# A change to a kernel

A Trainium2 kernel in Tile. Each change is traced through the code before it is run; then its result is given, and at the end why.

## The kernel

This version passes the check below. Parts that the changes do not touch are left out, as marked.

~~~python
from contextlib import ExitStack
import concourse.bass as bass
import concourse.tile as tile
from concourse import mybir
from concourse.bass import ds
from concourse.masks import make_identity
from concourse._compat import with_exitstack
F32 = mybir.dt.float32
F32R = mybir.dt.float32r
BF16 = mybir.dt.bfloat16
F8 = mybir.dt.float8e4
I32 = mybir.dt.int32
I16 = mybir.dt.int16
AF = mybir.ActivationFunctionType
OP = mybir.AluOpType
AX = mybir.AxisListType
PSUM = bass.MemoryType.PSUM
DRAM = bass.MemoryType.DRAM
DVE = mybir.EngineType.DVE
POOL = mybir.EngineType.Pool
PE = mybir.EngineType.PE
ACT = mybir.EngineType.Activation
SLOPE = 0.2
EPS = 1e-5
# ... lines 25 to 37 stand in the diff
    tc: tile.TileContext,
    x, src, dst,
    W1, a_src1, a_dst1, b1, g1, be1, Wr1, br1,
    W2, a_src2, a_dst2, b2, g2, be2, Wr2, br2,
    out,
):
    pool = ctx.enter_context(tc.tile_pool(name="flag", bufs=1))
    flag = pool.tile([1, 1], I32, name="flag")
    in_order(tc, x, src, dst, W1, a_src1, a_dst1, b1, g1, be1, Wr1, br1,
             W2, a_src2, a_dst2, b2, g2, be2, Wr2, br2, out, flag)
# ... lines 48 to 59 left out
):
    nc = tc.nc
    N, D = x.shape
    E = src.shape[0]
    H, C1 = a_src1.shape
    HC = H * C1
    C2 = W2.shape[1]
    P = 128
    NB = -(-N // P)
    LAST = N - (NB - 1) * P
    Q = 125
    F = E // Q
    NK1, NK2 = D // 128, HC // 128
# ... lines 73 to 83 stand in the diff
        return min(GB * P, N - gi * GB * P)
    def tiles_of(b):
        return J if b < NB - 1 else JL
    const = ctx.enter_context(tc.tile_pool(name="const", bufs=1))
    dram = ctx.enter_context(tc.tile_pool(name="dram", bufs=1, space=DRAM))
    table1 = dram.tile([N, HC], F32, name="table1")
    table2 = dram.tile([N, C2], F32, name="table2")
    h0T_d = dram.tile([NG, 128, NK1, GB * P], F32, name="h0T_d")
# ... lines 92 to 104 stand in the diff
    ident_b = const.tile([128, 128], BF16, name="ident_b")
    nc.vector.tensor_copy(ident_b, ident)
    ones_r = const.tile([2, P], F32R, name="ones_r")
    nc.vector.tensor_scalar(ones_r, ident[0:2, :P], 0.0, 1.0, op0=OP.mult, op1=OP.add)
    eps = const.tile([128, 1], F32, name="eps")
    nc.vector.memset(eps, EPS)
    iota_i = const.tile([128, 128], I32, name="iota_i")
    nc.gpsimd.iota(iota_i, pattern=[[1, 128]], base=0, channel_multiplier=0)
    iota_f = const.tile([128, 128], F32, name="iota_f")
    nc.vector.tensor_copy(iota_f, iota_i)
    node_i = const.tile([128, 1], I32, name="node_i")
# ... lines 116 to 122 stand in the diff
    at_last = const.tile([128, NB], I32, name="at_last")
    quarter_i = const.tile([128, 1], I32, name="quarter_i")
    nc.vector.tensor_scalar(quarter_i, node_i, 5, None, op0=OP.logical_shift_right)
    quarter_f = const.tile([128, 1], F32, name="quarter_f")
    nc.vector.tensor_copy(quarter_f, quarter_i)
    mine = const.tile([128, 4], BF16, name="mine")
    nc.vector.tensor_scalar(mine, iota_f[:, :4], quarter_f, None, op0=OP.is_equal)
    asad1 = const.tile([P, NB, 2 * H], F32, name="asad1")
    asad2 = const.tile([P, NB, 2], F32, name="asad2")
    for t in (asad1, asad2):
        nc.gpsimd.memset(t[:, NB - 1, :], 0.0)
    mark = const.tile([128, 1], F32, name="mark")
    flag_f = const.tile([1, 1], F32, name="flag_f")
    def bcast(vec, n, parts=P):
        return bass.AP(tensor=vec.tensor, offset=vec.offset, ap=[[0, parts], [1, n]])
# ... lines 138 to 151 left out
    def split_biases(pool):
# ... lines 153 to 160 left out
        nc.vector.tensor_sub(lo, v, hi.bitcast(F32))
        for i, t in enumerate((hi, lo)):
            nc.sync.dma_start(parts_d[i, :].rearrange("(p c) -> p c", p=128), t.bitcast(F32))
    def bias_rows(pool, name):
# ... lines 165 to 172 stand in the diff
        ti = pool.tile(shape, I32, name=name + "i")
        nc.vector.tensor_copy(ti, t)
        q = pool.tile(shape, F32, name=name + "q")
        nc.vector.tensor_copy(q, ti)
        nc.vector.scalar_tensor_tensor(t, q, -float(by), v, op0=OP.mult, op1=OP.add)
        up = pool.tile(shape, F32, name=name + "u")
        nc.vector.tensor_scalar(up, t, float(by), None, op0=OP.is_ge)
        nc.vector.tensor_add(q, q, up)
        nc.vector.tensor_scalar(up, t, 0.0, None, op0=OP.is_lt)
        nc.vector.tensor_sub(q, q, up)
        nc.vector.scalar_tensor_tensor(t, q, -float(by), v, op0=OP.mult, op1=OP.add)
        return q, t
    def edge_list(ep, pe):
        d_i = ep.tile([Q, F + 1], I32, name="d_i")
        nc.sync.dma_start(d_i[:, :F], dst.rearrange("(p f) -> p f", f=F))
        nc.sync.dma_start(d_i[:Q - 1, F:], dst.rearrange("(p f) -> p f", f=F)[1:, 0:1])
        end = ep.tile([1, 1], I32, name="end")
        nc.vector.memset(end, -1)
# ... lines 191 to 291 stand in the diff
                yield
            for t, to in ((k16, rel_s), (s16, idx_s)):
                tf = ep.tile([NB, S], F32, tag="tf", name="tf")
                nc.vector.tensor_copy(tf, t)
                yield
                pt = pe.tile([128, 512], F32, name="pe")
                for j in range(J):
                    nc.tensor.transpose(pt[:, j * NB:(j + 1) * NB], tf[:, j * 128:(j + 1) * 128], ident[:NB, :NB])
                for _ in range(3):
                    yield
                nc.vector.tensor_copy(to.rearrange("p (b j) -> p j b", j=J),
                                      pt[:, :J * NB].rearrange("p (j b) -> p j b", b=NB))
            hi_i = ep.tile([128, NB * J], I32, name="hi_i")
            nc.vector.tensor_scalar(hi_i, idx_s, P.bit_length() - 1, None, op0=OP.logical_shift_right)
            for o, e, j in CLASSES:
# ... lines 307 to 353 stand in the diff
        nc.vector.scalar_tensor_tensor(p, iota_f[:, :NB], float(J), p, op0=OP.mult, op1=OP.add)
        nc.vector.tensor_copy(at_last, p)
    def folded(tmp, heads, cols, a_s, a_d, q):
        t = tmp.tile([128, 4, heads * cols], F32, name="ab")
        for i, a in enumerate((a_s, a_d)):
            q.dma_start(t[:, i, :], bcast(a, heads * cols, 128))
        return [t[:, i, :] for i in range(4)]
    def fold(abs_, w, nk, heads, cols, to):
        for h in range(heads):
            cs = slice(h * cols, (h + 1) * cols)
            for k in range(nk):
                for m in range(2):
                    nc.vector.scalar_tensor_tensor(abs_[2 + m][:, cs], w[:, k, cs], 1.0, abs_[m][:, cs],
                                                   op0=OP.mult, op1=OP.mult,
                                                   accum_out=to[:, k, m * heads + h:m * heads + h + 1])
# ... lines 369 to 371 left out
        P = z.shape[0]
# ... lines 373 to 377 left out
        for _ in range(apart):
# ... lines 379 to 381 left out
        for _ in range(apart // 2 + 1):
# ... lines 383 to 386 left out
    def parts_of(pool, v, n, name):
        part = pool.tile([P, 3, n], BF16, name=name, bufs=1)
# ... lines 389 to 394 left out
    def window(pool, b):
        t = pool.tile([128, WIN], I16, name="near", bufs=3)
        for q in range(4):
            o = b * S + 512 * q
            nc.sync.dma_start(t[32 * q:32 * q + 32], rel16_d[o:o + WIN][None, :].to_broadcast([32, WIN]))
        return t
    def one_hot(pool, list_, n, name, bufs=3):
        oh = pool.tile([128, n], BF16, name=name, bufs=bufs)
        nc.vector.tensor_scalar(oh, list_, node_f, None, op0=OP.is_equal)
        return oh
    def by_quarter(t, v, n, heads):
        for i in range(3):
            nc.vector.tensor_tensor(t[:, :, :, i, :], v(i)[:, :, None, :].to_broadcast([P, n, 4, 2 * heads]),
# ... lines 408 to 420 stand in the diff
        for j0 in range(0, J, G):
            n = min(G, J - j0)
            pq = pp.tile([128, 512], F32, name="pq", bufs=nq)
            q = pq[:, :n * heads * NB].rearrange("p (j h b) -> p j h b", h=heads, b=NB)
            for j in range(n):
                o = POS.index(j0 + j) * 128
# ... lines 427 to 435 left out
    def weights(heads, own, al, alo_d, sr, rows, pp, nq, fill, steps):
        R, G = heads * NB, group_of(heads)
# ... lines 438 to 444 left out
        keep = sr.tile([R, S + 2], BF16, name="keep")
# ... lines 446 to 449 left out
        def to_rows(t, n_fill):
            for j0 in range(0, J, 4):
                n = min(4, J - j0)
                pq = pp.tile([128, 512], F32, name="pq", bufs=nq)
# ... lines 454 to 459 left out
        def to_slots(t, then, n_fill):
            for j0 in range(0, J, G):
                n = min(G, J - j0)
                pq = pp.tile([128, 512], F32, name="pq", bufs=nq)
# ... lines 464 to 478 left out
        nc.vector.scalar_tensor_tensor(fl(al), fl(al), SLOPE, fl(al), op0=OP.mult, op1=OP.max)
# ... lines 480 to 496 left out
        nc.vector.tensor_mul(al, al, s)
        nc.vector.tensor_scalar(eo, eo, 2.0, None, op0=OP.mult)
        alo = own.rearrange("p j v b -> p (j v b)")[:, :NB * J * (heads + 1)].rearrange(
            "p (b j c) -> p b j c", j=J, c=heads + 1)
        for o, e, j in CLASSES:
            nc.vector.tensor_tensor(alo.rearrange("p b j c -> p j c b")[:, j::4, :heads, :], eo[:, o:e], s[:, o:e], OP.mult)
        nc.scalar.activation(alo[:, :, :, heads], rel_s.rearrange("p (b j) -> p b j", j=J), AF.Copy)
# ... lines 504 to 510 stand in the diff
        def filled(n):
            for _ in range(n):
                next(fill, None)
        a_s, a_d = own[:, :, 0, :], own[:, :, 1, :]
        C = WIN // 128
        R = 4 * NB
        pen = sr.tile([R, WIN + 1], BF16, name="pen")
        for q in range(4):
            nc.sync.dma_start(pen[q * NB:(q + 1) * NB], bass.AP(
# ... lines 520 to 526 left out
        for c0 in range(0, C, 4):
            n = min(4, C - c0)
            pq = pp.tile([128, 512], F32, name="pq", bufs=3)
# ... lines 530 to 532 left out
            nc.scalar.activation(xs[:, c0 * 128:(c0 + n) * 128], pq[:R, :n * 128], AF.Copy)
# ... lines 534 to 536 left out
        nc.vector.tensor_add(al, al, a_d)
        leaky(al)
        nc.vector.tensor_tensor_scan(fw, pen[:, 0:WIN], xs, -BIG, op0=OP.add, op1=OP.max)
        nc.vector.tensor_tensor_scan(bw[:, ::-1], pen[:, 1:WIN + 1][:, ::-1], xs[:, ::-1], -BIG, op0=OP.add, op1=OP.max)
        nc.vector.tensor_max(fw, fw, bw)
# ... lines 542 to 555 stand in the diff
        nc.scalar.activation(share, al, AF.Exp)
        nc.vector.tensor_sub(eo, eo, m)
        nc.scalar.activation(eo, eo, AF.Exp)
        nc.vector.tensor_scalar(ends[:, :, :, 1], al, -1.0, None, op0=OP.is_ge)
        nc.vector.scalar_tensor_tensor(ends[:, :, :, 2], eo, 2.0, ends[:, :, :, 1], op0=OP.mult, op1=OP.mult)
    def sums(heads, cols, table, al, alo_d, ahead, lag, gp, pp, end, more, pace):
# ... lines 562 to 575 left out
        def finish(b, own, pa, ao):
# ... lines 577 to 580 left out
            if heads == 1:
                at = pa[:r, 1, f:f + 3]
# ... lines 583 to 613 left out
        with tc.manual_schedule(engines={PE, ACT, DVE}):
            for b in range(NB):
                own = gp.tile([128, width], F32, name="own", bufs=3)
# ... lines 617 to 659 left out
    with tc.tile_pool(name="m1", bufs=1) as mp:
        al1 = mp.tile([128, J, H, NB], F32, name="al1")
# ... lines 662 to 673 left out
        with tc.tile_pool(name="h0", bufs=1) as hp, tc.tile_pool(name="pm1", bufs=1, space=PSUM) as pm1, \
                ExitStack() as right, tc.manual_schedule(engines={PE}):
            w1 = mp.tile([128, NK1, W1C], F32, tag="W", name="w1")
# ... lines 677 to 680 left out
            own = so.tile([128, J, 2 * H, NB], F32, name="own")
            tabs = so.tile([P, 3, H, NB], BF16, name="tabs")
            cnt = so.tile([128, NB], F32, name="cnt")
            with tc.tile_pool(name="w1", bufs=1) as wp, tc.tile_pool(name="d1", bufs=2) as dp, \
                    tc.tile_pool(name="pd1", bufs=1, space=PSUM) as pp, \
# ... lines 686 to 707 left out
                def flip(b):
                    gi, o = b // GB, (b % GB) * P
                    if o == 0:
                        h0[gi] = (hp if gi < EARLY else wp).tile([128, NK1, cols_of(gi)], F32, name=f"h0_{gi}")
                    r = rows_of(b)
                    xt = ring[:r, b % AHEAD]
                    for k0 in range(0, NK1, 3):
                        pt = pp.tile([128, 4, 128], F32, name="pt", bufs=3)
                        for k in range(3):
                            nc.tensor.transpose(pt[:, k, :r], xt[:, (k0 + k) * 128:(k0 + k + 1) * 128],
                                                ident[:r, :r])
                        nc.scalar.activation(h0[gi][:, k0:k0 + 3, o:o + r], pt[:, :3, :r], AF.Relu)
                    if b + AHEAD < NB:
                        fetch(b + AHEAD)
                    if gi >= EARLY and (b % GB == GB - 1 or b == NB - 1):
                        nc.sync.dma_start(h0T_d[gi][:, :, :o + r], h0[gi])
# ... lines 724 to 753 left out
                def fold_w2():
                    with tc.tile_pool(name="wf", bufs=2, side="right", reuse_waits="tile") as fp:
# ... lines 756 to 774 left out
                def own_lookups():
                    with tc.tile_pool(name="sd1", bufs=1, side="right", reuse_waits="tile") as sb:
# ... lines 777 to 808 left out
                def beside():
                    with tc.tile_pool(name="fa", bufs=1, side="right", reuse_waits="tile") as ap:
# ... lines 811 to 813 left out
                    with tc.tile_pool(name="el", bufs=1, side="right", reuse_waits="tile") as ep:
# ... lines 815 to 871 left out
            scr = mp.tile([128, 2 * S], F32, tag="W", name="scr")
            with tc.tile_pool(name="pq1", bufs=1, space=PSUM) as pp:
                with tc.tile_pool(name="sb1", bufs=1) as sb:
                    n = J * H * NB
                    pick = scr[:, :n].rearrange("p (j h b) -> p j h b", h=H, b=NB)
                    for b in range(NB):
                        for _ in range(4 + b % 2):
                            next(fill, None)
                        t = sb.tile([128, S], I16, name="s", bufs=2)
                        nc.sync.dma_start(t, slo16_d[b * S:(b + 1) * S][None, :].to_broadcast([128, S]))
                        ohs = one_hot(sb, t, S, "ohs")
                        nc.gpsimd.dma_start(hot_d[b, :, :S], ohs)
                        ohh = sb.tile([128, J, NB], BF16, name="ohh", bufs=3)
# ... lines 885 to 896 stand in the diff
                with tc.tile_pool(name="sr1", bufs=1) as sr:
                    weights(H, own, al1, alo1_d, sr, scr, pp, 4, fill, (16, 14, 18, 22))
                for _ in fill:
                    pass
        with tc.tile_pool(name="w2", bufs=1, reuse_waits="tile") as wp, tc.tile_pool(name="e1", bufs=2, reuse_waits="tile") as ep, \
                tc.tile_pool(name="g1", bufs=1, reuse_waits="tile") as gp, tc.tile_pool(name="pg1", bufs=1, space=PSUM) as pp:
            w2 = mp.tile([128, NK2, R2], F32, tag="W", name="w2")
# ... lines 904 to 931 left out
            def later():
                for gi in range(EARLY, NG):
                    yield from residual(gi)
            nc.vector.tensor_copy(w2[:, :, C2:], wa2)
            def end1(b, z, _):
# ... lines 937 to 945 left out
                def flip(k0):
                    pt = pp.tile([128, 512], F32, name="p2", bufs=2).rearrange("p (k n) -> p k n", n=128)
                    for k in range(4):
                        nc.tensor.transpose(pt[:, k, :r], z[:, (k0 + k) * 128:(k0 + k + 1) * 128], ident[:r, :r])
                    return pt
                def turn(k0, pt):
                    for k in range(4):
# ... lines 953 to 964 stand in the diff
                halves = [(0, 384), (384, R2 - 384)]
                pms = [pp.tile([128, 512], F32, name="p2", bufs=2)[:r] for _ in range(2)]
                for k in range(NK2):
                    for pm, (o, n) in zip(pms, halves):
# ... lines 969 to 971 left out
                        yield
                for pm, (o, n) in zip(pms, halves):
                    nc.scalar.activation(row[:, o:o + 384], pm[:, :384], AF.Copy)
# ... lines 975 to 981 stand in the diff
        ends2 = mp.tile([128, J, NB, 3], F32, name="ends2")
        nc.vector.memset(ends2[:, :, :, 0:1], 1.0)
        ball_r = bias_rows(mp, "ball_r")
# ... lines 985 to 1011 left out
        def ahead_of(first, end, apart):
            load(first)
            load(first + 1)
            for b in range(first, end):
                load(b + 2)
                yield from residual(b, apart)
        wr2 = mp.tile([128, NK2, C2], F32, name="wr2")
        with tc.tile_pool(name="ps2", bufs=1, space=PSUM, reuse_waits="tile") as pp:
            fill = ahead_of(0, FIRST, 5)
# ... lines 1021 to 1029 stand in the diff
                    tabd = sb.tile([P, NB, 4, 3, 2], BF16, name="tabd", bufs=1)
                    v = lambda i: part[:, i, :].rearrange("p (b v) -> p b v", v=2)
                    by_quarter(tabd, v, NB, 1)
# ... lines 1033 to 1043 stand in the diff
                        if b == 5:
# ... lines 1045 to 1051 stand in the diff
                for _ in fill:
                    pass
        more = ahead_of(FIRST, NB, 3)
        each = (NB - FIRST) * (NK2 + 3) / ((NB - 1.5) * len(ROUNDS))
        with tc.tile_pool(name="w3", bufs=1, reuse_waits="tile") as wp, tc.tile_pool(name="e2", bufs=2, reuse_waits="tile") as ep, \
                tc.tile_pool(name="g2", bufs=1, reuse_waits="tile") as gp, tc.tile_pool(name="pg2", bufs=1, space=PSUM, reuse_waits="tile") as pp:
# ... lines 1058 to 1079 left out
):
    nc = tc.nc
    N, D = x.shape
    E = src.shape[0]
    H, C1 = a_src1.shape
    HC = H * C1
    C2 = W2.shape[1]
    P = 125
    NB = N // P
    NT = E // P
    TB = 5
# ... lines 1091 to 1095 left out
    NI = NB * KB
    assert NI % P == 0
    NIK = NI // P
    const = ctx.enter_context(tc.tile_pool(name="const", bufs=1))
    state = ctx.enter_context(tc.tile_pool(name="state", bufs=1))
    dram = ctx.enter_context(tc.tile_pool(name="dram", bufs=1, space=DRAM))
    table1 = dram.tile([N, R1], F32, name="table1")
# ... lines 1103 to 1106 left out
    ident = const.tile([128, 128], F32, name="ident")
# ... lines 1108 to 1110 left out
    iota_i = const.tile([P, P], I32, name="iota_i")
    nc.gpsimd.iota(iota_i, pattern=[[1, P]], base=0, channel_multiplier=0)
    iota_f = const.tile([P, P], F32, name="iota_f")
# ... lines 1114 to 1125 left out
        return bass.AP(tensor=vec.tensor, offset=vec.offset, ap=[[0, parts], [1, n]])
    def rows(t, b):
        return t[b * P:(b + 1) * P, :]
    def edges_prologue():
        with tc.tile_pool(name="ep", bufs=1) as ep, tc.tile_pool(name="epp", bufs=1, space=PSUM) as epp:
# ... lines 1131 to 1136 left out
                pt = epp.tile([P, NT], F32, name="pt" + name)
# ... lines 1138 to 1149 left out
            node_i = ep.tile([NB, 1], I32, name="node_i")
# ... lines 1151 to 1178 left out
            tri = ep.tile([NB, 2, NB], F32, name="tri")
# ... lines 1180 to 1203 left out
            first = ep.tile([P, 1, NB], F32, name="first")
# ... lines 1205 to 1278 left out
    def attend(heads, cols, R, table):
# ... lines 1280 to 1286 left out
        with tc.tile_pool(name="gp", bufs=1) as gp, tc.tile_pool(name="lw", bufs=2) as lw, \
                tc.tile_pool(name="lp", bufs=1, space=PSUM) as lp:
# ... lines 1289 to 1343 left out
                pq = lp.tile([P, TB, 2 * heads], F32, name="pq")
# ... lines 1345 to 1381 left out
    with tc.tile_pool(name="w1", bufs=1) as wp, tc.tile_pool(name="d1", bufs=2) as dp:
# ... lines 1383 to 1483 left out
~~~

## The check

Each version is built for the chip and then run in the instruction-level simulator with its race detector on. The run must end, and the outputs must be finite and agree with the reference within bounds. A version can fail by a data race, a semaphore race, a deadlock, NaN or inf, wrong values, a read of memory that it has not written, or a refusal by the build. The simulator fills memory that was never written with NaN and refuses most reads of bytes that still belong to an earlier tile. Tile gives a tile its slot at its first write; tiles of one tag take their slots in the order in which the code first writes them, while other ready work may be reordered; a deadlock over slots is found when the kernel is built. The race detector takes semaphore waits and drains, with what follows from them, as order. Queue order serves between TensorE's matmuls and transposes, except in the row-tile case below; on another engine it does not order a compute instruction's write after an earlier compute instruction's read, whatever the distance. It also counts as data races, when nothing orders them, two engines on one PSUM bank and 32-partition quadrant, reads included; two matmuls from different row tiles of one tiling mode into one bank and quadrant; and two Pool instructions in which different Q7 cores both read or both write the same 16 partitions, the cores being counted from each operand's start partition. A wait on an engine's compute instruction covers its earlier compute instructions. Most reads of SBUF or PSUM bytes last written under another tensor's name are refused, padding included.

## Change 1, to the kernel above

~~~diff
--- before.py
+++ after.py
@@ -25,13 +25,14 @@
 BIG = 1e30
 J = 17
 S = J * 128
-QUARTERS = [(0,), (0,), (0,), (0, 1), (0, 1), (1,), (1,), (1, 2), (1, 2), (2,), (2,), (2, 3), (2, 3), (3,), (3,), (3,), (3,)]
-ROUNDS = [(0, 5, 9, 14), (1, 6, 10, 15), (2, 7, 13), (3, 11), (4, 12), (8, 16)]
+QUARTERS = [(0,), (0,), (0,), (0,), (0, 1), (1,), (1,), (1,), (1, 2), (2,), (2,), (2,), (2, 3), (3,), (3,), (3,), (3,)]
+ROUNDS = [(0, 5, 9, 13), (1, 6, 10, 14), (4, 11, 15), (2, 8, 16), (3, 7, 12)]
 CODE = 4096
-WIN = 768
-FROM = [0, 5, 10, 14]
-POS = [FROM[(j + 1) % 4] + (j + 1) // 4 - 1 for j in range(J)]
-CLASSES = [(0, 4, 3), (4, 9, 0), (9, 13, 1), (13, 17, 2)]
+WIN = 640
+FROM = [0, 5, 9, 13]
+POS = [FROM[j % 4] + j // 4 for j in range(J)]
+CLASSES = [(0, 5, 0), (5, 9, 1), (9, 13, 2), (13, 17, 3)]
+HOT = 3264
 @with_exitstack
 def preln_gat2_kernel(
     ctx: ExitStack,
@@ -73,11 +74,12 @@
     R2 = C2 + 2
     GB = 4
     NG = (NB + GB - 1) // GB
-    JL = min(J, -(-LAST * (E // N) // 128))
-    SI = S + P
-    SEC = 4
-    L = S // SEC
-    assert F * Q == E and SEC * NB <= 128 and L * SEC == S and N < CODE and (NB + 1) * P * CODE < 1 << 24
+    JL = 4 * -(-LAST // 32)
+    NQ = 4 * NB
+    W = WIN + 64
+    EV = -(-E // 32)
+    assert F * Q == E and NQ <= 128 and N < CODE - 2 and (NB + 1) * P * CODE < 1 << 24
+    assert HOT >= S + WIN + J * NB
     def rows_of(b):
         return P if b < NB - 1 else LAST
     def cols_of(gi):
@@ -92,13 +94,14 @@
     r1T_d = dram.tile([NB, 128, NK2, P], F32, name="r1T_d")
     h1T_d = dram.tile([NB, 128, NK2, P], F32, name="h1T_d")
     alo1_d = dram.tile([128 * NB * J, H + 1], F32, name="alo1_d")
-    pk_d = dram.tile([E + SI], I32, name="pk_d")
-    rel16_d = dram.tile([P + NB * S], I16, name="rel16_d")
+    pk_d = dram.tile([EV * 32 + W], I32, name="pk_d")
+    views_d = dram.tile([EV, W], I32, name="views_d")
+    rel16_d = dram.tile([NB * S], I16, name="rel16_d")
     src16_d = dram.tile([NB * S], I16, name="src16_d")
     slo16_d = dram.tile([NB * S], I16, name="slo16_d")
     keep_d = dram.tile([H * NB, S + 2], BF16, name="keep_d")
-    near_d = dram.tile([P + NB * S + 2], BF16, name="near_d")
-    hot_d = dram.tile([NB, 128, S + WIN + J * NB], F8, name="hot_d")
+    near_d = dram.tile([NB * S + 2], BF16, name="near_d")
+    hot_d = dram.tile([NB, 128, HOT], F8, name="hot_d")
     parts_d = dram.tile([2, C2], F32, name="parts_d")
     ident = const.tile([128, 128], F32, name="ident")
     make_identity(nc, ident)
@@ -116,7 +119,8 @@
     nc.gpsimd.iota(node_i, pattern=[[0, 1]], base=0, channel_multiplier=1)
     node_f = const.tile([128, 1], F32, name="node_f")
     nc.vector.tensor_copy(node_f, node_i)
-    starts = const.tile([1, NB], I32, name="starts")
+    view = const.tile([128, 1], I32, name="view")
+    ahead_s = const.tile([128, 1], F32, name="ahead_s")
     rel_s = const.tile([128, NB * J], F32, name="rel_s")
     idx_s = const.tile([128, NB * J], I32, name="idx_s")
     hi_s = const.tile([128, NB * J], F32, name="hi_s")
@@ -165,8 +169,6 @@
         t = pool.tile([2, C2], F32R, name=name)
         nc.sync.dma_start(t.bitcast(F32), parts_d)
         return t
-    def start_of(b):
-        return nc.values_load(starts[0:1, b:b + 1], engines=[POOL], min_val=0, max_val=E)
     def divided(pool, v, shape, name, by=P):
         t = pool.tile(shape, F32, name=name + "t")
         nc.vector.tensor_scalar(t, v, 1.0 / by, -0.5 + 0.5 / by, op0=OP.mult, op1=OP.add)
@@ -191,101 +193,166 @@
         nc.sync.dma_start(d_i[Q - 1:, F:], end)
         s_i = ep.tile([Q, F], I32, name="s_i")
         nc.sync.dma_start(s_i, src.rearrange("(p f) -> p f", f=F))
-        pad = ep.tile([128, SI // 128], I32, name="pad")
+        tail = EV * 32 + W - E
+        pad = ep.tile([1, tail], I32, name="pad")
         nc.vector.memset(pad, NB * P * CODE)
-        nc.sync.dma_start(pk_d[E:].rearrange("(p f) -> p f", p=128), pad)
-        none = ep.tile([1, P], I16, name="none")
-        nc.vector.memset(none, P)
-        nc.sync.dma_start(rel16_d[:P], none)
+        nc.sync.dma_start(pk_d[E:], pad)
         yield
         d_f = ep.tile([Q, F + 1], F32, name="d_f")
         nc.vector.tensor_copy(d_f, d_i)
         s_f = ep.tile([Q, F], F32, name="s_f")
         nc.vector.tensor_copy(s_f, s_i)
-        cnt = ep.tile([Q, NB + 2], F32, name="cnt")
-        nc.vector.memset(cnt, 0.0)
         own = ep.tile([Q, F], F32, name="own")
         nc.vector.tensor_tensor(own, d_f[:, :F], s_f, OP.is_equal)
         end_ = ep.tile([Q, F], F32, name="end_")
         nc.vector.tensor_tensor(end_, d_f[:, :F], d_f[:, 1:], OP.not_equal)
         nc.vector.tensor_tensor(own, own, end_, OP.mult)
-        nc.vector.tensor_reduce(cnt[:, NB + 1:], own, axis=AX.X, op=OP.add)
+        nc.vector.tensor_scalar(s_f, s_f, 1.0, None, op0=OP.add)
         nc.vector.scalar_tensor_tensor(s_f, own, float(CODE - 1), s_f, op0=OP.mult, op1=OP.max)
         pk = ep.tile([Q, F], I32, name="pk")
         nc.vector.scalar_tensor_tensor(pk, d_f[:, :F], float(CODE), s_f, op0=OP.mult, op1=OP.add)
         nc.sync.dma_start(pk_d[:E].rearrange("(p f) -> p f", f=F), pk)
-        d16 = ep.tile([Q, F], I16, name="d16")
-        nc.vector.tensor_copy(d16, d_f[:, :F])
-        for b in range(1, NB):
-            if b % 9 == 1:
-                yield
-            less = ep.tile([Q, F], BF16, name="less", bufs=3)
-            nc.vector.tensor_scalar(less, d16, float(b * P), 0.0, op0=OP.is_lt, op1=OP.add,
-                                    accum_out=cnt[:, b:b + 1])
+        nc.gpsimd.dma_start(views_d, bass.AP(tensor=pk_d.tensor, offset=pk_d.offset, ap=[[32, EV], [1, W]]))
+        yield
+        cnt = ep.tile([Q, NQ + 3], F32, name="cnt")
+        first = ep.tile([Q, 1], I32, name="first")
+        nc.vector.tensor_scalar(first, d_i[:, 0:1], 5, None, op0=OP.logical_shift_right)
+        mark = ep.tile([Q, 6], F32, name="marks")
+        for i in range(3):
+            nc.vector.tensor_scalar(mark[:, i:i + 1], first, float(i + 1), None, op0=OP.add)
+        below = ep.tile([Q, 2], F32, name="below")
+        nc.vector.tensor_scalar(mark[:, 3:6], mark[:, 0:3], 32.0, None, op0=OP.mult)
+        for i in range(2):
+            less = ep.tile([Q, F], BF16, name="less", bufs=2)
+            nc.vector.tensor_scalar(less, d_f[:, :F], mark[:, 3 + i:4 + i], 0.0, op0=OP.is_lt, op1=OP.add,
+                                    accum_out=below[:, i:i + 1])
+        NT = NQ + 1
+        nc.vector.tensor_scalar(cnt[:, :NT], iota_f[:Q, :NT], mark[:, 2:3], float(F), op0=OP.is_ge, op1=OP.mult)
+        part = ep.tile([Q, NT], F32, name="part")
+        for i in range(2):
+            nc.vector.tensor_scalar(part, iota_f[:Q, :NT], mark[:, i:i + 1], below[:, i:i + 1],
+                                    op0=OP.is_equal, op1=OP.mult)
+            nc.vector.tensor_add(cnt[:, :NT], cnt[:, :NT], part)
+        yield
+        nc.vector.tensor_reduce(cnt[:, NT:NT + 1], own, axis=AX.X, op=OP.add)
         down = ep.tile([Q, F], F32, name="down")
         nc.vector.tensor_tensor(down, d_f[:, :F], d_f[:, 1:], OP.is_gt)
-        nc.vector.tensor_reduce(cnt[:, NB:NB + 1], down, axis=AX.X, op=OP.add)
+        nc.vector.tensor_reduce(cnt[:, NT + 1:], down, axis=AX.X, op=OP.add)
+        nc.vector.tensor_tensor(below[:, 0:1], d_f[:, F - 1:F], mark[:, 5:6], OP.is_ge)
+        nc.vector.scalar_tensor_tensor(cnt[:, NT + 1:], below[:, 0:1], 2.0, cnt[:, NT + 1:], op0=OP.mult, op1=OP.add)
         ones = ep.tile([Q, 1], F32, name="ones")
         nc.vector.memset(ones, 1.0)
         p_c = pe.tile([128, 512], F32, name="pe")
-        nc.tensor.matmul(p_c[:1, :NB + 2], ones, cnt, start=True, stop=True)
+        nc.tensor.matmul(p_c[:1, :NQ + 3], ones, cnt, start=True, stop=True)
         yield
-        tot = ep.tile([1, NB + 2], F32, name="tot")
-        nc.vector.tensor_copy(tot, p_c[:1, :NB + 2])
-        nc.vector.tensor_copy(starts, tot[:, :NB])
-        bad = ep.tile([1, NB + 2], F32, name="bad")
-        nc.vector.tensor_scalar(bad[:, NB:NB + 1], tot[:, NB:NB + 1], 1.0, None, op0=OP.is_gt)
-        nc.vector.tensor_scalar(bad[:, NB + 1:], tot[:, NB + 1:], float(N), None, op0=OP.not_equal)
-        nc.vector.tensor_scalar(bad[:, NB - 1:NB], tot[:, NB - 1:NB], float(E - JL * 128 - LAST), None, op0=OP.is_lt)
-        nc.vector.tensor_sub(bad[:, :NB - 1], tot[:, 1:NB], tot[:, :NB - 1])
-        nc.vector.tensor_scalar(bad[:, :NB - 1], bad[:, :NB - 1], float(SI), None, op0=OP.is_gt)
+        tot = ep.tile([1, NQ + 3], F32, name="tot")
+        nc.vector.tensor_copy(tot, p_c[:1, :NQ + 3])
+        bad = ep.tile([1, NQ + 3], F32, name="bad")
+        nc.vector.memset(bad, 0.0)
+        nc.vector.tensor_scalar(bad[:, NT:NT + 1], tot[:, NT:NT + 1], float(N), None, op0=OP.not_equal)
+        nc.vector.tensor_scalar(bad[:, NT + 1:], tot[:, NT + 1:], 1.0, None, op0=OP.is_gt)
+        size = ep.tile([1, NQ], F32, name="size")
+        nc.vector.memset(size, 32.0 + 512.0)
+        full = LAST // 32
+        o = 4 * (NB - 1) + full
+        nc.vector.memset(size[:, o:], 512.0)
+        nc.vector.memset(size[:, o:o + 1], 512.0 + LAST % 32)
+        nc.vector.tensor_sub(size, tot[:, 1:NT], size)
+        nc.vector.tensor_sub(size, size, tot[:, :NQ])
+        shift = ep.tile([1, NQ], F32, name="shift")
+        nc.vector.memset(shift, 0.0)
+        over = ep.tile([1, NQ], F32, name="over")
+        s4, x4, o4 = [v.rearrange("p (b q) -> p b q", q=4) for v in (shift, size, over)]
+        for q in range(4):
+            nc.vector.tensor_add(o4[:, :, q], s4[:, :, q], x4[:, :, q])
+            if q < 3:
+                nc.vector.tensor_scalar(s4[:, :, q + 1], o4[:, :, q], 0.0, None, op0=OP.max)
+        nc.vector.tensor_scalar(bad[:, :NQ], over, 128.0, None, op0=OP.is_gt)
+        o = 4 * (NB - 1) + JL // 4 - 1
+        nc.vector.tensor_scalar(bad[:, o:o + 1], over[:, o:o + 1], 0.0, None, op0=OP.is_gt)
+        nc.vector.tensor_sub(over, tot[:, :NQ], shift)
+        nc.vector.tensor_scalar(size, over, 0.0, None, op0=OP.is_lt)
+        nc.vector.tensor_max(bad[:, :NQ], bad[:, :NQ], size)
         nc.vector.tensor_reduce(flag_f, bad, axis=AX.X, op=OP.max)
+        nc.vector.tensor_copy(flag, flag_f)
+        at = ep.tile([1, NQ], I32, name="at")
+        nc.vector.tensor_scalar(at, over, 0.0, float(E - 1), op0=OP.max, op1=OP.min)
+        low = ep.tile([1, NQ], I32, name="low")
+        nc.vector.tensor_scalar(low, at, 31, None, op0=OP.bitwise_and)
+        two = ep.tile([1, 2, NQ], F32, name="two")
+        nc.vector.tensor_copy(two[:, 1], low)
+        nc.vector.tensor_scalar(at, at, 5, None, op0=OP.logical_shift_right)
+        nc.vector.tensor_copy(two[:, 0], at)
+        p_c = pe.tile([128, 512], F32, name="pe")
+        for i in range(2):
+            nc.tensor.matmul(p_c[:NQ, i:i + 1], two[:, i], ones[:1], start=True, stop=True)
+        yield
+        nc.vector.tensor_copy(view[:NQ], p_c[:NQ, 0:1])
+        nc.vector.tensor_scalar(ahead_s[:NQ], p_c[:NQ, 1:2], float(CODE), None, op0=OP.mult)
     def windows(pe):
-        W = L + P
         with tc.tile_pool(name="cw", bufs=1, side="right", reuse_waits="tile") as ep:
-            w = ep.tile([SEC * NB, W], I32, name="w_in")
-            at = bass.AP(tensor=pk_d.tensor, offset=pk_d.offset, ap=[[1, E + 1], [L, SEC], [1, W]])
-            for b in range(NB):
-                nc.gpsimd.dma_start(w[SEC * b:SEC * (b + 1), :], at[ds(start_of(b), 1)].rearrange("a q f -> (a q) f"))
+            n = NQ
+            w = ep.tile([n, W], I32, name="w_in")
+            nc.gpsimd.indirect_dma_start(
+                out=w, out_offset=None, in_=views_d[:, :],
+                in_offset=bass.IndirectOffsetOnAxis(ap=view[:n, 0:1], axis=0))
             base_i = ep.tile([128, 1], I32, name="base_i")
-            shift = (P * CODE).bit_length() - 1
-            nc.vector.tensor_scalar(base_i, node_i, SEC.bit_length() - 1, shift,
-                                    op0=OP.logical_shift_right, op1=OP.logical_shift_left)
+            shift = (32 * CODE).bit_length() - 1
+            nc.vector.tensor_scalar(base_i, node_i, shift, None, op0=OP.logical_shift_left)
             base = ep.tile([128, 1], F32, name="base")
             nc.vector.tensor_copy(base, base_i)
-            most = ep.tile([128, 1], F32, name="most")
-            nc.vector.memset(most, float(P * CODE))
-            nc.vector.memset(most[SEC * (NB - 1):], float(LAST * CODE))
+            q_i = ep.tile([128, 1], I32, name="q_i")
+            nc.vector.tensor_scalar(q_i, node_i, 3, None, op0=OP.bitwise_and)
+            back = ep.tile([128, 1], F32, name="back")
+            nc.vector.tensor_copy(back, q_i)
+            later = ep.tile([128, 1], F32, name="later")
+            nc.vector.tensor_scalar(later, back, 1.0, None, op0=OP.min)
+            nc.vector.scalar_tensor_tensor(back[:n], back[:n], 32.0 * CODE, ahead_s[:n], op0=OP.mult, op1=OP.subtract)
+            tails = ep.tile([n, P], I32, name="tails")
+            nc.vector.memset(tails, 0)
             yield
-            n = SEC * NB
             a = ep.tile([n, W], I32, name="w_a")
-            nc.vector.tensor_scalar(a, w, base[:n], most[:n], op0=OP.subtract, op1=OP.min)
             m = ep.tile([n, W], I32, name="w_m")
+            nc.vector.tensor_scalar(a, w, base[:n], None, op0=OP.subtract)
             nc.vector.tensor_scalar(m, a, CODE - 1, None, op0=OP.bitwise_and)
             nc.vector.scalar_tensor_tensor(w, m, float(CODE - 1), a, op0=OP.is_lt, op1=OP.mult)
-            t = ep.tile([n, W + P], I32, name="w_t")
+            nc.vector.scalar_tensor_tensor(a, w, 0.0, w, op0=OP.is_gt, op1=OP.mult)
+            nc.vector.scalar_tensor_tensor(w, a, float(32 * CODE), a, op0=OP.is_lt, op1=OP.mult)
+            nc.vector.tensor_scalar(a, w, 0.0, ahead_s[:n], op0=OP.is_gt, op1=OP.mult)
+            nc.vector.tensor_add(w, w, a)
+            t = ep.tile([n, W + 32], I32, name="w_t")
             nc.vector.memset(t[:, W:], 0)
+            yield
             s = 1
-            while s <= P:
+            while s <= 32:
                 nc.vector.tensor_scalar(m, w, s * CODE, None, op0=OP.bitwise_and)
                 nc.vector.scalar_tensor_tensor(t[:, :W], m, 0.0, w, op0=OP.is_gt, op1=OP.mult)
                 nc.vector.tensor_sub(a, w, t[:, :W])
                 nc.vector.tensor_add(w, a, t[:, s:s + W])
-                if s in (1, 4, 16):
+                if s in (2, 8):
                     yield
                 s *= 2
+            v = w[:, :WIN]
+            nc.vector.tensor_scalar(a[:, :WIN], v, 0.0, back[:n], op0=OP.is_gt, op1=OP.mult)
+            nc.vector.tensor_add(v, v, a[:, :WIN])
+            nc.sync.dma_start(tails[1:], w[:n - 1, 512:WIN])
             yield
-            nc.vector.tensor_scalar(m, w, CODE - 1, None, op0=OP.bitwise_and)
-            r16 = ep.tile([n, 3, L], I16, name="r16")
-            nc.vector.tensor_scalar(r16[:, 1], m[:, :L], float(N - 1), None, op0=OP.min)
+            nc.vector.scalar_tensor_tensor(w[:, :P], tails, later[:n], w[:, :P], op0=OP.mult, op1=OP.add)
+            r16 = ep.tile([n, 3, WIN], I16, name="r16")
+            nc.vector.tensor_scalar(m[:, :WIN], v, CODE - 1, None, op0=OP.bitwise_and)
+            nc.vector.tensor_scalar(m[:, :WIN], m[:, :WIN], 1.0, 0.0, op0=OP.subtract, op1=OP.max)
+            nc.vector.tensor_scalar(r16[:, 1], m[:, :WIN], float(N - 1), None, op0=OP.min)
             nc.vector.tensor_scalar(r16[:, 2], r16[:, 1], P - 1, None, op0=OP.bitwise_and)
-            nc.vector.tensor_scalar(a, w, CODE.bit_length() - 1, None, op0=OP.logical_shift_right)
-            nc.vector.tensor_copy(r16[:, 0], a[:, :L])
-            for i, d in enumerate((rel16_d[P:], src16_d, slo16_d)):
-                nc.sync.dma_start(d.rearrange("(p f) -> p f", f=L), r16[:, i])
+            nc.vector.tensor_scalar(a[:, :WIN], v, CODE.bit_length() - 1, None, op0=OP.logical_shift_right)
+            nc.vector.scalar_tensor_tensor(m[:, :WIN], v, 0.0, a[:, :WIN], op0=OP.is_gt, op1=OP.add)
+            nc.vector.tensor_scalar(r16[:, 0], m[:, :WIN], 1.0, None, op0=OP.subtract)
+            for i, d in enumerate((rel16_d, src16_d, slo16_d)):
+                for q in range(4):
+                    e = WIN if q == 3 else 512
+                    nc.sync.dma_start(d.rearrange("(b f) -> b f", f=S)[:, 512 * q:512 * q + e], r16[q::4, i, :e])
         with tc.tile_pool(name="wn", bufs=1, side="right", reuse_waits="tile") as ep:
             k16 = ep.tile([NB, S], I16, name="k16")
-            nc.sync.dma_start(k16, rel16_d[P:].rearrange("(b f) -> b f", f=S))
+            nc.sync.dma_start(k16, rel16_d.rearrange("(b f) -> b f", f=S))
             s16 = ep.tile([NB, S], I16, name="s16")
             nc.sync.dma_start(s16, src16_d.rearrange("(b f) -> b f", f=S))
             for _ in range(3):
@@ -307,47 +374,16 @@
                 nc.vector.tensor_copy(hi_s.rearrange("p (b j) -> p b j", j=J)[:, :, o:e],
                                       hi_i.rearrange("p (b j) -> p b j", j=J)[:, :, j::4])
             yield
-            v = rel_s.rearrange("p (b j) -> p b j", j=J)
-            out_ = ep.tile([128, NB, J], F32, name="out_")
-            nc.vector.memset(out_, 0.0)
-            for j in range(J):
-                q = QUARTERS[j][0]
-                if 32 * q > 0:
-                    nc.vector.tensor_scalar(out_[:, :, j], v[:, :, j], float(32 * q), None, op0=OP.is_lt)
-            yield
-            far = ep.tile([128, NB, J], F32, name="far")
-            nc.vector.memset(far, 0.0)
-            for j in range(J):
-                q = QUARTERS[j][-1]
-                if 32 * q + 32 < P:
-                    nc.vector.tensor_scalar(far[:, :, j], v[:, :, j], float(32 * q + 32), None, op0=OP.is_ge)
-            nc.vector.tensor_max(out_, out_, far)
-            bad = ep.tile([128, 2], F32, name="badw")
-            nc.vector.scalar_tensor_tensor(far[:, :NB - 1], v[:, :NB - 1], float(P), out_[:, :NB - 1],
-                                           op0=OP.is_lt, op1=OP.mult)
-            nc.vector.scalar_tensor_tensor(far[:, NB - 1:], v[:, NB - 1:], float(LAST), out_[:, NB - 1:],
-                                           op0=OP.is_lt, op1=OP.mult)
-            nc.vector.memset(bad, 1.0)
-            nc.vector.tensor_reduce(bad[:, 0:1], far.rearrange("p b j -> p (b j)"), axis=AX.X, op=OP.max)
-            yield
-            pt = pe.tile([128, 512], F32, name="pe")
-            nc.tensor.matmul(pt[:1, :1], bad[:, 1:], bad[:, 0:1], start=True, stop=True)
-            for _ in range(3):
-                yield
-            nc.vector.tensor_scalar(flag_f, pt[:1, :1], 0.5, flag_f, op0=OP.is_gt, op1=OP.max)
-            nc.vector.tensor_copy(flag, flag_f)
             keep = ep.tile([NB, S + 2], BF16, tag="tf", name="keep")
             nc.vector.memset(keep, 0.0)
             nc.vector.tensor_tensor(keep[:, 1:S], k16[:, 1:], k16[:, :S - 1], OP.is_equal)
             for h in range(H):
                 nc.sync.dma_start(keep_d[h * NB:(h + 1) * NB, :], keep)
-            nc.sync.dma_start(near_d[P:P + NB * S].rearrange("(b f) -> b f", f=S), keep[:, :S])
-            none = ep.tile([1, P], BF16, name="nearby")
-            nc.vector.memset(none, 0.0)
-            nc.sync.dma_start(near_d[:P], none)
-            nc.sync.dma_start(near_d[P + NB * S:], none[:, :2])
+            nc.sync.dma_start(near_d[:NB * S].rearrange("(b f) -> b f", f=S), keep[:, :S])
+            nc.sync.dma_start(near_d[NB * S:], keep[:1, :2])
     def last_slots(pool, upto):
         nc.vector.tensor_scalar(upto, upto, -1.0, 0.0, op0=OP.add, op1=OP.max)
+        nc.vector.tensor_scalar(upto, upto, float(S - 1), None, op0=OP.min)
         j, p = divided(pool, upto, [128, NB], "ul", 128)
         nc.vector.tensor_scalar(p, p, float(NB * J), None, op0=OP.mult)
         nc.vector.tensor_add(p, p, j)
@@ -408,13 +444,13 @@
                                     mine[:, None, :, None].to_broadcast([P, n, 4, 2 * heads]), OP.mult)
     def own_products(heads, pp, oh, tabd_b, bufs=1):
         n = 6 * heads
-        pd = pp.tile([128, 512], F32, name="pd", bufs=bufs)[:, :(J + 1) * n]
+        pd = pp.tile([128, 512], F32, name="pd", bufs=bufs)[:, :J * n]
         for c in range(WIN // 128):
             o = FROM[c % 4] + c // 4
             nc.tensor.matmul(pd[:, o * n:(o + 4) * n], oh[:, c * 128:(c + 1) * 128],
                              tabd_b.rearrange("p q t v -> p (q t v)"), start=(c == 0), stop=True,
                              skip_group_check=True)
-        return pd.rearrange("p (j t v) -> p v j t", t=3, v=2 * heads)[:, :, 1:]
+        return pd.rearrange("p (j t v) -> p v j t", t=3, v=2 * heads)
     def own_values(own, b, pd):
         nc.vector.tensor_reduce(own[:, :, :, b].rearrange("p j v -> p v j"), pd, axis=AX.X, op=OP.add)
     def source_values(heads, al, b, pp, nq, G, oh, tabs, ohh, pick):
@@ -504,7 +540,7 @@
         nc.sync.dma_start(alo_d.rearrange("(p r) c -> p r c", p=128),
                           alo.rearrange("p b j c -> p (b j) c"))
     def shares(wide, own, share, ends, sr, pp, fill, steps):
-        al = wide[:, 1:]
+        al = wide
         def leaky(v):
             f = v.rearrange("p j b -> p (j b)")
             nc.vector.scalar_tensor_tensor(f, f, SLOPE, f, op0=OP.mult, op1=OP.max)
@@ -542,14 +578,12 @@
         most, edge = [pp.tile([128, 512], F32, name="pq", bufs=3) for _ in range(2)]
         def back(t, o, c):
             nc.tensor.transpose(t[:, o:o + R], fw[:, c * 128:(c + 1) * 128], ident[:R, :R])
-        for o, c in ((0, 4), (5, 5), (4, 1), (9, 2), (13, 3)):
+        for o, c in ((1, 4), (0, 0), (5, 1), (9, 2), (13, 3)):
             back(most, o * NB, c)
-        for o, c in ((0, 0), (4, 5)):
-            back(edge, o * NB, c)
+        back(edge, 0, 4)
         filled(steps[1])
         nc.vector.tensor_max(m, most[:, :J * NB].rearrange("p (j b) -> p j b", b=NB), a_s)
-        nc.vector.tensor_max(m[:, 0:3], m[:, 0:3], edge[:, NB:4 * NB].rearrange("p (j b) -> p j b", b=NB))
-        nc.vector.tensor_max(m[:, 5:8], m[:, 5:8], edge[:, 4 * NB:7 * NB].rearrange("p (j b) -> p j b", b=NB))
+        nc.vector.tensor_max(m[:, 1:4], m[:, 1:4], edge[:, :3 * NB].rearrange("p (j b) -> p j b", b=NB))
         nc.vector.tensor_add(m, m, a_d)
         leaky(m)
         nc.vector.tensor_sub(al, al, m)
@@ -885,12 +919,38 @@
                         nc.vector.tensor_tensor(
                             ohh, iota_f[:, None, :NB].to_broadcast([128, J, NB]),
                             hi_s[:, b * J:(b + 1) * J, None].to_broadcast([128, J, NB]), OP.is_equal)
-                        nc.gpsimd.dma_start(hot_d[b, :, S + WIN:], ohh.rearrange("p j b -> p (j b)"))
+                        nc.gpsimd.dma_start(hot_d[b, :, S + WIN:S + WIN + J * NB], ohh.rearrange("p j b -> p (j b)"))
                         source_values(H, al1, b, pp, 4, group_of(H), ohs, tabs, ohh, pick)
+                of_i = so.tile([128, 128], I32, name="of_i")
+                nc.vector.tensor_scalar(of_i, iota_i, 5, None, op0=OP.logical_shift_right)
+                of_f = so.tile([128, 128], F32, name="of_f")
+                nc.vector.tensor_copy(of_f, of_i)
                 tri = so.tile([128, 128], F32, name="tri")
                 nc.vector.tensor_scalar(tri, iota_f, node_f, None, op0=OP.is_ge)
+                same = so.tile([128, 128], F32, name="same")
+                nc.vector.tensor_scalar(same, of_f, quarter_f, None, op0=OP.is_equal)
+                nc.vector.tensor_tensor(tri, tri, same, OP.mult)
+                spot = so.tile([4, 128], F32, name="spot")
+                nc.vector.tensor_scalar(spot, of_f[:4], node_f[:4], None, op0=OP.is_equal)
+                mine_f = so.tile([128, 4], F32, name="mine_f")
+                nc.vector.tensor_copy(mine_f, mine)
+                held_p = pp.tile([128, 512], F32, name="pq", bufs=4)
+                nc.tensor.matmul(held_p[:NB, :4], cnt, mine_f, start=True, stop=True)
+                held = so.tile([NB, 4], F32, name="held")
+                nc.vector.tensor_copy(held, held_p[:NB, :4])
+                begin = so.tile([NB, 4], F32, name="begin")
+                nc.vector.memset(begin, 0.0)
+                for q in range(3):
+                    nc.vector.tensor_add(begin[:, q + 1:q + 2], begin[:, q:q + 1], held[:, q:q + 1])
+                    nc.vector.tensor_scalar(begin[:, q + 1:q + 2], begin[:, q + 1:q + 2], 512.0 * (q + 1), None,
+                                            op0=OP.max)
+                begin_p = pp.tile([128, 512], F32, name="pq", bufs=4)
+                nc.tensor.transpose(begin_p[:4, :NB], begin, ident[:NB, :NB])
+                turned = so.tile([4, NB], F32, name="turned")
+                nc.vector.tensor_copy(turned, begin_p[:4, :NB])
                 upto_p = pp.tile([128, 512], F32, name="pq", bufs=4)
-                nc.tensor.matmul(upto_p[:, :NB], tri, cnt, start=True, stop=True)
+                nc.tensor.matmul(upto_p[:, :NB], tri, cnt, start=True, stop=False)
+                nc.tensor.matmul(upto_p[:, :NB], spot, turned, start=False, stop=True)
                 upto = so.tile([128, NB], F32, name="upto")
                 nc.vector.tensor_copy(upto, upto_p[:, :NB])
                 last_slots(so, upto)
@@ -953,12 +1013,10 @@
                         nc.scalar.activation(hT[:, k0 + k, :r], pt[:, k, :r], AF.Relu,
                                              bias=be1_c[:, k0 + k:k0 + k + 1], scale=g1_c[:, k0 + k:k0 + k + 1])
                     nc.vector.tensor_add(hT[:, k0:k0 + 4, :r], hT[:, k0:k0 + 4, :r], rt[:, k0:k0 + 4, :r])
-                first = flip(0)
+                halves = flip(0), flip(4)
                 yield
-                turn(0, first)
-                second = flip(4)
-                yield
-                turn(4, second)
+                turn(0, halves[0])
+                turn(4, halves[1])
                 nc.sync.dma_start(h1T_d[b][:, :, :r], hT[:, :, :r])
                 yield
                 row = ep.tile([P, C2], F32, name="row2")[:r]
@@ -975,7 +1033,7 @@
                     if n > 384:
                         nc.vector.tensor_copy(asad2[:r, b, :], pm[:, 384:n])
                 store_rows(nc.sync, table2, b, row)
-            sums(H, C1, table1, al1, alo1_d, 15, 1, gp, pp, end1, later(), (0, 0, 0.5, 2.5, 2.0, 1.5))
+            sums(H, C1, table1, al1, alo1_d, 15, 1, gp, pp, end1, later(), (0, 0, 0.8, 2.3, 3.4))
     with tc.tile_pool(name="m2", bufs=1, reuse_waits="tile") as mp, \
             tc.tile_pool(name="pr2", bufs=1, space=PSUM, reuse_waits="tile") as pr:
         al2 = mp.tile([128, J, 1, NB], F32, name="al2")
@@ -1021,9 +1079,8 @@
             with tc.tile_pool(name="so2", bufs=1, side="right", reuse_waits="tile") as so, \
                     tc.manual_schedule(engines={PE}):
                 own = so.tile([128, J, 2, NB], F32, name="own")
-                wide = so.tile([128, J + 1, NB], F32, name="wide")
-                nc.vector.memset(wide[:, 0], 0.0)
-                al = wide[:, 1:, None, :]
+                wide = so.tile([128, J, NB], F32, name="wide")
+                al = wide[:, :, None, :]
                 with tc.tile_pool(name="sb2", bufs=2, side="right", reuse_waits="tile") as sb:
                     part = parts_of(sb, asad2.rearrange("p b v -> p (b v)"), NB * 2, "part")
                     tabs = sb.tile([P, 3, 1, NB], BF16, name="tabs", bufs=1)
@@ -1033,11 +1090,11 @@
                     for i in range(3):
                         nc.vector.tensor_copy(tabs[:, i], v(i)[:, :, :1].rearrange("p b h -> p h b"))
                     for b in range(NB):
-                        hot = sb.tile([128, S + WIN + J * NB], F8, name="hot", bufs=4)
+                        hot = sb.tile([128, HOT], F8, name="hot", bufs=4)
                         nc.sync.dma_start(hot, hot_d[b])
                         pick = sb.tile([128, J, 1, NB], F32, name="pick")
                         source_values(1, al, b, pp, 3, J, hot, tabs,
-                                      hot[:, S + WIN:].rearrange("p (j b) -> p j b", b=NB), pick)
+                                      hot[:, S + WIN:S + WIN + J * NB].rearrange("p (j b) -> p j b", b=NB), pick)
                         own_values(own, b, own_products(1, pp, hot[:, S:S + WIN], tabd[:, b]))
                         if 1 <= b <= NK2:
                             nc.sync.dma_start(wr2[:, b - 1, :], Wr2[(b - 1) * 128:b * 128, :])
@@ -1045,7 +1102,7 @@
                             load(0)
                         if b > NB - 5:
                             next(fill)
-                        if b == NB - 7:
+                        if b == NB - 2:
                             behind = nc.gpsimd.tensor_copy(mark, al[:, 0, 0, b:b + 1]).ins
                 with tc.tile_pool(name="sr2", bufs=1, side="right", reuse_waits="tile") as sr:
                     shares(wide, own, al2[:, :, 0, :], ends2, sr, pp, fill, (5, 4))
~~~

### Trace

1. Hunks in order.
 - Constants: WIN 768→640, new QUARTERS, ROUNDS (6→5), FROM, POS, CLASSES, HOT=3264.
 - Sizes: JL, NQ=4*NB, W=704, EV.
 - DRAM: pk_d made smaller, views_d added, rel16_d and near_d lose their P-element front, hot_d becomes HOT wide.
 - Const tiles: view and ahead_s replace starts; `start_of` is gone.
 - edge_list: counts per 32-node section, flags, start rows through PSUM "pe".
 - windows: one indirect DMA, compaction, tails, three lists.
 - The quarter check is removed; near_d and last_slots are changed.
 - own_products, shares: J positions instead of J+1.
 - Layer 1: section starts in `so` and three "pq" tiles.
 - end1: both flips before the turns, tag "p2".
 - Layer 2: wide, hot, and the place of `behind`.

2. Sizes. HOT is S+WIN+J*NB rounded up to 64 if NB=24: 2176+640+408=3224, rounded to 3264. J=17 with one self edge per node suggests N=3000, E=51000. Then LAST=56, NQ=96, F=408, EV=1594, tail=712. These are inferences; the input shapes are not printed. The assertions hold: 96≤128, 3000<4094, 25*128*4096=13107200<2^24.

3. pk_d and views_d: are all bytes written? pk_d has 51008+704=51712 elements. `pk_d[:E]` and `pk_d[E:]` cover it, with pad [1,712]; the old `rel16_d[:P], none` had the same [1,n] into [n] form. The view reads up to 32*1593+704=51680. In bounds, and every views_d row is written.

4. Counts. NT=97; cnt has 99 columns: 97 thresholds, own at 97, order at 98. For a row whose first node is in section f, thresholds ≤f give 0, f+1 and f+2 give `below`, and ≥f+3 give F. A row reaching section f+3 adds 2 to the last column and sets bad. `bad` is zeroed first, so column 96 is not unwritten. Pointer scalars `mark` and `below` are both F32.

5. Starts. `over` = shift+count−544, and shift of the next section is max(over,0). A window from `at` needs at most low+544+over ≤31+544+128=703≤704. `at` is clamped to [0,E−1], so view ≤50999>>5=1593, the last row. Two K=1 matmuls write columns 0 and 1 of one bank; the second start clears bits but not data, as the Trainium skill says of PSUM, so column 0 survives. `view[:NQ]` and `ahead_s[:NQ]` are written before `view[:n]` and `ahead_s[:n]` are read; n=96.

6. Compaction. Is the displacement bounded? It is rel+low ≤31+31=62, and bits 1..32 are walked; t has W+32 columns and its tail is memset. An element at i lands at i−low−rel, because one own edge is removed per earlier node. Words lie below 2^24, so DVE fp32 arithmetic is exact.

7. Tails. `tails` is memset, rows 1.. come from `w[:n - 1, 512:WIN]`, and `later` zeroes each q=0 row. The next section begins after `shift` empty slots, so the sum has no collision. Lists: q=0..2 write 512 columns each and q=3 writes 640, giving 1536+640=2176=S. All of rel16_d, src16_d and slo16_d is covered. `r16[q::4]` steps only the leading partition dim, and of a DMA.

8. Empty slots are now rel −1 rather than a large value. `one_hot` with is_equal never matches −1. The source is clamped to 0 by `op1=OP.max`, so lookups stay finite. The uses in left-out lines of sums are not printed.

9. window(): last offset b*S+1536+640=(b+1)*S, in bounds. near_d: the largest read with WIN+1 ends at NB*S+1 of NB*S+2, and `keep[:1, :2]` fills the end.

10. Classes. POS(j)=FROM[j%4]+j//4; class 0 holds j=0,4,8,12,16 at 0..4. own_products: c=0..4 gives o=0,5,9,13,1. Only c=0 clears the bank; c=4 adds on positions 1..3 and overwrites 4. With 408 columns at four heads, one bank suffices. All 17 positions are written.

11. shares. `most` gets c=4 at 1..4 and then c=0 over 0..3, so position 4 keeps c=4. `edge` columns 0..3 stand for positions 1..4, and `m[:, 1:4]` takes the first three. This agrees with step 10.

12. ROUNDS: the five tuples hold 0..16 once each and no tuple repeats a quarter: (0,5,9,13) → 0,1,2,3; (4,11,15) → {0,1},2,3; (2,8,16) → 0,{1,2},3; (3,7,12) → 0,1,{2,3}. Pace has five entries. Last block: JL=4*2=8, and the `over` of section 93 must be ≤0, so no edge passes slot 1023.

13. Layer 1 starts. held = cnt^T·mine_f, [24,4]; begin is the running maximum with 512(q+1), equal to 512(q+1)+shift. Transposed to [4,24], it enters upto_p as a second matmul, start=False, after tri with start=True. K=128 and K=4 are different tiling modes, not two row tiles of one, so queue order serves. Three pq tiles fit four slots, each followed by its copy.

14. end1. `halves = flip(0), flip(4)` holds both p2 slots across a yield. Can that lock? turn() reads only flips already issued, and both precede the pms tiles. A p2 tile written by the interleaved generator would wait for ACT. Whether another use of p2 sits in left-out lines is not shown; no cycle follows from the printed ones.

15. hot. `nc.sync.dma_start(hot, hot_d[b])` reads 3264 columns, while the printed writers cover 0..S and S+WIN..3224, plus presumably S..S+WIN in left-out lines. With NB=24, 40 columns per row stay unwritten in DRAM. Does anything use them? The reads of hot end at `S + WIN + J * NB`, so no compute sees that NaN fill. The bytes belong to no earlier tile. The copy alone is a real risk of a refusal, the largest found, but no NaN reaches arithmetic.

16. `behind` now depends on block NB−2, still written by source_values in the same trip. SBUF: edge_list grows by a few KiB in a pool whose total cannot be formed.

17. Weighing: the index algebra closes throughout. The riskiest new access is the padded hot load, limited by the slice `hot[:, S + WIN:S + WIN + J * NB]`; the p2 slots and space come after it. A pass is the likelier outcome, with a refused unwritten read as the main alternative.

Verdict before the run: it passes the check (chance of passing: 64 in 100).

### Result

The version produced NaN or inf.

~~~text
NonfiniteError: hot_d_77 has 2944 nan elements, 0.7046568627450981%
~~~

## Trying a fix

Step 15 named this load. The message's percentage makes `hot_d_77` a 128 × 3264 block, so 2944 NaN elements are 23 columns per row. That gives J*NB=425, NB=25, and written width 3241. The load must stop there; HOT can stay the row pitch.

~~~diff
--- before.py
+++ after.py
@@ -1092,5 +1092,5 @@
                     for b in range(NB):
                         hot = sb.tile([128, HOT], F8, name="hot", bufs=4)
-                        nc.sync.dma_start(hot, hot_d[b])
+                        nc.sync.dma_start(hot[:, :S + WIN + J * NB], hot_d[b, :, :S + WIN + J * NB])
                         pick = sb.tile([128, J, 1, NB], F32, name="pick")
                         source_values(1, al, b, pp, 3, J, hot, tabs,
~~~

The load now covers exactly the 3241 columns that hold one-hots, and every printed use of `hot` ends there, so neither the DRAM padding nor the tile's last 23 columns is read. Tile sizes, slots and the number of DMAs are unchanged. What remains is a fault the stop hid: a race or wrong values in layer 2, where `shares` and the new window positions rest partly on lines not shown. A pass is likelier. Chance of passing: 77 in 100.

The patched version passed the check.

The pass confirms that bounding the load removes the NaN and that the check finds no second fault behind it; the patched version was not run on a chip. The patch removes the unwritten read, adds no order, and `HOT` stays the row pitch. As far as the printed lines show, no result depended on the padding, so the patch quiets the check and leaves the computed values as they were. "every printed use of `hot` ends there" is too strong: `source_values` receives `hot` whole, and its reads stand partly in left-out lines. No other printed line loads `hot_d`.

## Why change 1 failed

The check's own statement decides the case: memory never written holds NaN, and a DMA's source is read like any operand, whatever later becomes of the copy. Before the change `hot_d` was exactly `S + WIN + J * NB` wide and its last writer ran to the row's end, so a whole-row load was covered.

On a chip the padding would only land in columns of `hot` that the printed uses, up to `S + WIN + J * NB`, never read, so only the checker objects (not run on a chip).

The trace in hindsight. Step 15 called the copy alone a real risk of a refusal, then discounted it with "no NaN reaches arithmetic", as if only a compute operand counted. The stated check already covered it: the DMA is itself a reader. Step 17 then ranked a certain event, present on every schedule, as a mere alternative to a pass. It also expected a refusal of the read, where the result was NaN.

Step 2's inference NB = 24 is wrong. NB is 25, so NQ is 100, and the gap is 23 columns, not the 40 of step 15. With it N = 3000 falls, as do the figures built on it: 96 and 25*128*4096 in step 2's assertions, the width 3224 in steps 2 and 15 (3241), NT = 97 and the 99 columns of `cnt` in step 4 (101 and 103) with its columns 96, 97 and 98 (100, 101 and 102), n = 96 in step 5, section 93 in step 12 and the `[24,4]` and `[4,24]` tiles in step 13. LAST = 56, JL = 8, E = 51000 and the sizes taken from E in steps 2, 3 and 5 lose their basis, though the message does not show them false. The comparison of two symbols, `HOT` against `S + WIN + J * NB`, needed no input shapes: `HOT` - S - WIN is 448, not a multiple of J = 17, so some columns stay unwritten for every NB that the assertion admits.

To carry over. When a change pads a DRAM array and its writers stop short of the new width, check that every whole-row DMA load stops there too, or that the padding is written before the load. Under this checker the load of unwritten padding fails by itself, even if no later instruction uses it.
